# A change to a kernel

A Trainium2 kernel in Tile for eight cores. Each change is traced through the code before it is run; then its result is given, and at the end why.

## The inputs

From the reference program:

~~~python
kernel_name = 'mk_seq_postln_d1_jaxref_r4_f1e456'
_drawn_inputs = setup_float32
def setup_float32(seed: int=0):
    np.random.seed(seed)
    _w = jnp.asarray
    def _L0_attn_setup():
        import jax, jax.numpy as jnp
        import numpy as np
        HIDDEN = 256
        HEADS = 16
        key = jax.random.key(0)
        ks = jax.random.split(key, 7)
        s = 1.0 / np.sqrt(HIDDEN)
        return {'x': jax.random.normal(ks[0], (4, 1024, HIDDEN), dtype=jnp.float32), 'Wq': jax.random.uniform(ks[1], (HIDDEN, HIDDEN), jnp.float32, -s, s), 'bq': jax.random.uniform(ks[2], (HIDDEN,), jnp.float32, -s, s), 'Wk': jax.random.uniform(ks[3], (HIDDEN, HIDDEN), jnp.float32, -s, s), 'bk': jax.random.uniform(ks[4], (HIDDEN,), jnp.float32, -s, s), 'Wv': jax.random.uniform(ks[5], (HIDDEN, HIDDEN), jnp.float32, -s, s), 'bv': jax.random.uniform(ks[6], (HIDDEN,), jnp.float32, -s, s)}
    _L0_attn_in = _L0_attn_setup()
    def _L0_ffn_setup():
        import jax, jax.numpy as jnp
        import numpy as np
        BLOCK = 16
        _GRID = jnp.array([0.0, 0.5, 1.0, 1.5, 2.0, 3.0, 4.0, 6.0], dtype=jnp.float32)
        _MID = jnp.array([0.25, 0.75, 1.25, 1.75, 2.5, 3.5, 5.0], dtype=jnp.float32)
        def fp4_quant_dequant(x):
            shape = x.shape
            xb = x.reshape(shape[:-1] + (shape[-1] // BLOCK, BLOCK))
            scale = jnp.max(jnp.abs(xb), axis=-1, keepdims=True) / 6.0
            scale = jnp.maximum(scale, jnp.float32(1e-12))
            xn = xb / scale
            idx = jnp.searchsorted(_MID, jnp.abs(xn))
            q = _GRID[idx] * jnp.sign(xn) * scale
            return q.reshape(shape)
        def fp4_linear(x, w):
            xq = fp4_quant_dequant(x)
            wq = fp4_quant_dequant(w)
            return jnp.einsum('bsk,nk->bsn', xq, wq)
        key = jax.random.key(0)
        k1, k2, k3, k4 = jax.random.split(key, 4)
        H, I = (256, 704)
        x = jax.random.normal(k1, (4, 1024, H), dtype=jnp.float32)
        w_gate = jax.random.normal(k2, (I, H), dtype=jnp.float32) * 0.02
        w_up = jax.random.normal(k3, (I, H), dtype=jnp.float32) * 0.02
        w_down = jax.random.normal(k4, (H, I), dtype=jnp.float32) * 0.02
        return {'x': x, 'w_gate': w_gate, 'w_up': w_up, 'w_down': w_down}
    _L0_ffn_in = _L0_ffn_setup()
    _d = {'L0_attn_x': _L0_attn_in['x'], 'L0_attn_Wq': _L0_attn_in['Wq'], 'L0_attn_bq': _L0_attn_in['bq'], 'L0_attn_Wk': _L0_attn_in['Wk'], 'L0_attn_bk': _L0_attn_in['bk'], 'L0_attn_Wv': _L0_attn_in['Wv'], 'L0_attn_bv': _L0_attn_in['bv'], 'L0_ffn_w_gate': _L0_ffn_in['w_gate'], 'L0_ffn_w_up': _L0_ffn_in['w_up'], 'L0_ffn_w_down': _L0_ffn_in['w_down']}
    _x0 = _d['L0_attn_x']
    _d['L0_attn_x'] = jax.random.normal(jax.random.fold_in(jax.random.key(0), 1), (8, 512, 256), dtype=_x0.dtype)
    del _x0
    return _d
def setup_float32(seed=0):
    import zlib
    import numpy as np
    out = dict(_drawn_inputs(seed))
    spreads = {}
    factors = {}
    for name, (base, spread) in spreads.items():
        noise = np.random.default_rng([zlib.crc32(name.encode()), seed]).standard_normal(out[name].shape)
        drawn = base * np.exp(spread * noise) if base else spread * noise
        out[name] = jnp.asarray(drawn.astype(out[name].dtype))
    for name, factor in factors.items():
        out[name] = (out[name] * factor).astype(out[name].dtype)
    return out
def setup_inputs():
    return {k: jnp.asarray(v).astype(jnp.bfloat16) for k, v in setup_float32(0).items()}
~~~

## The kernel

This version passes the check below.

~~~python
import math
import concourse.bass as bass
from concourse import mybir
from concourse.masks import make_identity
BF = mybir.dt.bfloat16
F32 = mybir.dt.float32
I16 = mybir.dt.int16
ALU = mybir.AluOpType
ACT = mybir.ActivationFunctionType
AX = mybir.AxisListType
PSUM = bass.MemoryType.PSUM
E = mybir.EngineType
PE, DVE, ACTE, POOL = E.PE, E.DVE, E.Activation, E.Pool
CORES = [list(range(8))]
def input_shard_spec():
    return {
        "L0_attn_x": (("core_a", "core_b", "hbm"), None, None),
        "L0_ffn_w_gate": (("core_a", "core_b", "hbm"), None),
        "L0_ffn_w_up": (("core_a", "core_b", "hbm"), None),
        "L0_ffn_w_down": (("core_a", "core_b", "hbm"), None),
    }
def kernel(tc, ins, outs):
    nc = tc.nc
    out = outs[0]
    x = ins["L0_attn_x"]
    wq, wk, wv = ins["L0_attn_Wq"], ins["L0_attn_Wk"], ins["L0_attn_Wv"]
    bq, bv = ins["L0_attn_bq"], ins["L0_attn_bv"]
    wg, wu, wd = ins["L0_ffn_w_gate"], ins["L0_ffn_w_up"], ins["L0_ffn_w_down"]
    V, S, G, T, SY = nc.vector, nc.scalar, nc.gpsimd, nc.tensor, nc.sync
    with nc.allow_low_precision("bf16 activations"), \
            tc.manual_schedule(engines={PE, DVE, ACTE, POOL}), \
            tc.tile_pool(name="sb", bufs=1) as sb, \
            tc.tile_pool(name="wk", bufs=2) as wkp, \
            tc.tile_pool(name="ps", bufs=4, space=PSUM) as psp:
        def psB(shape, dt, name):
            return psp.tile(shape, dt, name=name, tag="B")
        def psA(shape, dt, name):
            return psp.tile(shape, dt, name=name, tag="A", bufs=2)
        xs = sb.tile([128, 4, 256], BF, name="xs")
        wqs = sb.tile([128, 2, 256], BF, name="wqs")
        wks = sb.tile([128, 2, 256], BF, name="wks")
        wvs = sb.tile([128, 2, 256], BF, name="wvs")
        W = sb.tile([128, 608], BF, name="W")
        bqv = sb.tile([128, 2, 2], BF, name="bqv")
        warm = sb.tile([128, 512], BF, name="warm")
        V.memset(warm[:], 0.0)
        V.memset(W[:, 256:608], 0.0)
        SY.dma_start(out=xs[:], in_=x[0].rearrange("(t p) d -> p t d", p=128))
        SY.dma_start(out=wqs[:], in_=wq.rearrange("(c p) d -> p c d", p=128))
        SY.dma_start(out=wks[:], in_=wk.rearrange("(c p) d -> p c d", p=128))
        SY.dma_start(out=W[0:88, 0:256], in_=wg[:, :])
        SY.dma_start(out=W[88:128, 0:256], in_=wu[0:40, :])
        SY.dma_start(out=W[0:48, 256:512], in_=wu[40:88, :])
        for s in range(2):
            SY.dma_start(out=W[64 + 32 * s:96 + 32 * s, 256:608], in_=wd[:, 352 * s:352 * s + 352])
        SY.dma_start(out=bqv[:, 0, :], in_=bq.rearrange("(c p) -> p c", p=128))
        SY.dma_start(out=wvs[:], in_=wv.rearrange("(c p) d -> p c d", p=128))
        SY.dma_start(out=bqv[:, 1, :], in_=bv.rearrange("(c p) -> p c", p=128))
        S.preload_act_table_set("natural_log_exp_and_others")
        ident = sb.tile([128, 128], BF, name="ident")
        make_identity(nc, ident[:])
        eps = sb.tile([128, 1], F32, name="eps")
        V.memset(eps[:], 1e-5)
        ones = sb.tile([1, 128], BF, name="ones")
        V.memset(ones[:], 1.0)
        bmask = sb.tile([128, 4, 32], BF, name="bmask")
        V.memset(bmask[:], 0.0)
        for j in range(4):
            V.memset(bmask[32 * j:32 * j + 32, j, :], 1.0)
        cen = sb.tile([128, 2, 256], BF, name="cen")
        G.memset(cen[:], -1.0 / 256.0)
        for c in range(2):
            G.tensor_scalar(cen[:, c, 128 * c:128 * c + 128], ident[:], 1.0, -1.0 / 256.0, ALU.mult, ALU.add)
        mine = sb.tile([128, 544], BF, name="mine")
        G.memset(mine[:, 352:544], 0.0)
        pwm = psA([128, 512], F32, "pwm")
        for _ in range(6):
            T.matmul(pwm[:], warm[:, 0:128], warm[:], start=True, stop=True)
        xT = sb.tile([128, 2, 512], BF, name="xT")
        pxT = [psB([128, 512], BF, f"pxT{c}") for c in range(2)]
        for c in range(2):
            for t in range(4):
                T.transpose(pxT[c][:, 128 * t:128 * t + 128], xs[:, t, 128 * c:128 * c + 128], ident[:])
        S.copy(xT[:, 0, :], pxT[0][:])
        V.tensor_copy(xT[:, 1, :], pxT[1][:])
        As = sb.tile([128, 2, 256], BF, name="As")
        pA = psB([128, 2, 256], F32, "pA")
        for c in range(2):
            for e in range(2):
                T.matmul(pA[:, c, :], wqs[:, e, 128 * c:128 * c + 128], wks[:, e, :], start=(e == 0), stop=(e == 1))
        S.copy(As[:, 0, :], pA[:, 0, :])
        V.tensor_copy(As[:, 1, :], pA[:, 1, :])
        pT = psA([128, 2, 512], F32, "pT")
        for c in range(2):
            for k in range(2):
                T.matmul(pT[:, c, :], As[:, k, 128 * c:128 * c + 128], xT[:, k, :], start=(k == 0), stop=(k == 1))
        us = sb.tile([128, 2], F32, name="us")
        pu = psB([128, 2], F32, "pu")
        for c in range(2):
            for e in range(2):
                T.matmul(pu[:, c:c + 1], wks[:, e, 128 * c:128 * c + 128], bqv[:, 0, e:e + 1], start=(e == 0), stop=(e == 1))
        V.tensor_copy(us[:], pu[:])
        Ts = sb.tile([128, 2, 512], BF, name="Ts")
        S.activation(Ts[:, 0, :], pT[:, 0, :], ACT.Identity, bias=us[:, 0:1])
        V.tensor_scalar(Ts[:, 1, :], pT[:, 1, :], us[:, 1:2], None, ALU.add)
        pS = psB([128, 4, 32], F32, "pS")
        for t in range(4):
            for j in range(4):
                r = 128 * t + 32 * j
                for c in range(2):
                    T.matmul(pS[32 * j:32 * j + 32, t, :], Ts[:, c, r:r + 32], xT[:, c, r:r + 32],
                             start=(c == 0), stop=(c == 1), tile_position=(0, 32 * j))
        wvT = sb.tile([128, 2, 256], BF, name="wvT")
        pW = psA([128, 2, 256], F32, "pW")
        for c in range(2):
            for e in range(2):
                T.matmul(pW[:, c, :], wvs[:, e, 128 * c:128 * c + 128], cen[:, e, :], start=(e == 0), stop=(e == 1))
        pb = psB([1, 256], F32, "pb")
        for e in range(2):
            T.matmul(pb[:], bqv[:, 1, e:e + 1], cen[:, e, :], start=(e == 0), stop=(e == 1))
        S.copy(wvT[:], pW[:])
        bvc = sb.tile([1, 256], BF, name="bvc")
        S.copy(bvc[:], pb[:])
        def b3(ap, shape):
            return ap.unsqueeze(2).broadcast_to(shape)
        smax = sb.tile([128, 4], F32, name="smax")
        V.tensor_reduce(smax[:], pS[:], AX.X, ALU.max)
        amW = sb.tile([128, 38], F32, name="amW")
        sd = sb.tile([128, 4, 32], F32, name="sd")
        V.tensor_tensor(sd[:], pS[:], b3(smax[:], [128, 4, 32]), ALU.subtract)
        V.tensor_reduce(amW[:], W[:].rearrange("p (k e) -> p k e", e=16), AX.X, ALU.max, apply_absolute_value=True)
        pe = sb.tile([128, 4, 32], F32, name="pe")
        S.activation(pe[:], sd[:], ACT.Exp)
        ssum = sb.tile([128, 4], F32, name="ssum")
        V.tensor_reduce(ssum[:], pe[:], AX.X, ALU.add)
        sW = sb.tile([128, 38, 2], BF, name="sW")
        V.tensor_scalar(sW[:], b3(amW[:], [128, 38, 2]), 1.0 / 3.0, 2e-12, ALU.mult, ALU.max)
        V.reciprocal(ssum[:], ssum[:])
        rW = sb.tile([128, 38], F32, name="rW")
        V.reciprocal(rW[:], sW[:, :, 0])
        pn = sb.tile([128, 4, 32], BF, name="pn")
        V.tensor_tensor(pn[:], pe[:], b3(ssum[:], [128, 4, 32]), ALU.mult)
        vW = sb.tile([128, 8, 76], BF, name="vW")
        pnT = sb.tile([128, 4, 32], BF, name="pnT")
        V.transpose(pnT[:], pn[:])
        V.tensor_tensor(vW[:].rearrange("p e (k h) -> p e k h", h=2), W[:].rearrange("p (k h e) -> p e k h", h=2, e=8),
                        rW[:].unsqueeze(1).unsqueeze(3).broadcast_to([128, 8, 38, 2]), ALU.mult)
        pt = sb.tile([128, 4, 4, 32], BF, name="pt")
        V.tensor_tensor(pt[:], pnT[:].unsqueeze(2).broadcast_to([128, 4, 4, 32]),
                        bmask[:].unsqueeze(1).broadcast_to([128, 4, 4, 32]), ALU.mult)
        mW = sb.tile([128, 8, 76], I16, name="mW")
        def magic(m, v):
            V.tensor_scalar(m, v.bitcast(I16), 0x7FFF, None, ALU.bitwise_and)
            V.tensor_scalar(m, m.bitcast(BF), 0.75, 64.0, ALU.max, ALU.mult)
        magic(mW[:], vW[:])
        V.tensor_tensor(vW[:], vW[:], mW[:], ALU.add)
        V.tensor_tensor(vW[:], vW[:], mW[:], ALU.subtract)
        qA = sb.tile([128, 8, 32], BF, name="qA")
        qB = sb.tile([128, 8, 44], BF, name="qB")
        sWf = sW[:].rearrange("p k h -> p (k h)")
        V.tensor_tensor(qA[:], vW[:, :, 0:32], sWf[:, 0:32].unsqueeze(1).broadcast_to([128, 8, 32]), ALU.mult)
        qU = sb.tile([48, 8, 32], BF, name="qU")
        V.tensor_tensor(qU[:], vW[0:48, :, 32:64], sWf[0:48, 32:64].unsqueeze(1).broadcast_to([48, 8, 32]), ALU.mult)
        V.tensor_tensor(qB[64:128], vW[64:128, :, 32:76], sWf[64:128, 32:76].unsqueeze(1).broadcast_to([64, 8, 44]), ALU.mult)
        Vs = sb.tile([128, 4, 256], BF, name="Vs")
        for h in range(2):
            pV = psA([128, 2, 256], F32, "pV")
            for i in range(2):
                t = 2 * h + i
                for c in range(2):
                    T.matmul(pV[:, i, :], xT[:, c, 128 * t:128 * t + 128], wvT[:, c, :], start=(c == 0), stop=False)
                T.matmul(pV[:, i, :], ones[:], bvc[:], start=False, stop=True)
            S.copy(Vs[:, 2 * h:2 * h + 2, :], pV[:])
        pY = [psB([128, 2, 256], F32, f"pY{h}") for h in range(2)]
        for h in range(2):
            for i in range(2):
                t = 2 * h + i
                for c in range(2):
                    T.matmul(pY[h][:, i, :], xT[:, c, 128 * t:128 * t + 128], cen[:, c, :], start=(c == 0), stop=False)
                T.matmul(pY[h][:, i, :], pt[:, t].rearrange("p j r -> p (j r)"), Vs[:, t, :], start=False, stop=True)
        pG = psA([128, 2, 176], BF, "pG")
        for c in range(2):
            T.transpose(pG[:, c, 0:128], qA[:, 4 * c:4 * c + 4, :].rearrange("p e k -> p (e k)"), ident[:])
            T.transpose(pG[:, c, 128:176], qU[:, 4 * c:4 * c + 4, :].rearrange("p e k -> p (e k)"), ident[:48, :48])
        V.tensor_copy(mine[:, 0:352].rearrange("p (x e b) -> p x e b", x=4, e=8),
                      pG[:].rearrange("p c (w b e) -> p (c w) e b", w=2, e=8))
        pD = psA([128, 3, 64], BF, "pD")
        qBf = qB[64:128].rearrange("p e b -> p (e b)")
        for ch in range(3):
            n = 128 if ch < 2 else 96
            T.transpose(pD[:n, ch, :], qBf[:, 128 * ch:128 * ch + n], ident[64:128, 64:128])
        V.tensor_copy(mine[:, 352:480], pD[:, 0:2, :].rearrange("p a f -> p (a f)"))
        V.tensor_copy(mine[:96, 480:544], pD[:96, 2, :])
        every = sb.tile([128, 8, 544], BF, name="every")
        with tc.collective(replica_groups=CORES, shared_outs=[every[:]], sems=1) as cc:
            (recv,) = cc.sems
            inc = cc.remote_dma_broadcast_einops(every[:], mine[:], remote_sem=recv, repeat="R p f -> S p R f")
            cc.wait_inc(recv, inc, acquire=[every[:]])
        x1 = sb.tile([128, 4, 8, 32], BF, name="x1")
        xq = sb.tile([128, 4, 8, 32], BF, name="xq")
        xqT = sb.tile([128, 2, 512], BF, name="xqT")
        for h in range(2):
            ssq = wkp.tile([128, 2], F32, name="ssq")
            for i in range(2):
                junk = wkp.tile([128, 256], BF, name="junk")
                S.activation(junk[:], pY[h][:, i, :], ACT.Square, accum_out=ssq[:, i:i + 1])
            am = wkp.tile([128, 2, 16], F32, name="amx")
            V.tensor_reduce(am[:], pY[h][:].rearrange("p t (kb e) -> p t kb e", e=16), AX.X, ALU.max, apply_absolute_value=True)
            rstd = wkp.tile([128, 2], F32, name="rstd")
            S.activation(rstd[:], ssq[:], ACT.Ln, scale=1.0 / 256.0, bias=eps[:])
            S.activation(rstd[:], rstd[:], ACT.Exp, scale=-0.5)
            for i in range(2):
                t = 2 * h + i
                S.activation(x1[:, t].rearrange("p e (k h) -> p e k h", h=2),
                             pY[h][:, i, :].rearrange("p (k h e) -> p e k h", e=8, h=2),
                             ACT.Identity, scale=rstd[:, i:i + 1])
            V.tensor_tensor(am[:], am[:], b3(rstd[:], [128, 2, 16]), ALU.mult)
            s = wkp.tile([128, 2, 32], BF, name="sx")
            s2 = s[:].rearrange("p t (k h) -> p (t k) h", h=2)
            V.tensor_scalar(s2, b3(am[:].rearrange("p t k -> p (t k)"), [128, 32, 2]), 1.0 / 3.0, 2e-12, ALU.mult, ALU.max)
            rr = wkp.tile([128, 32], F32, name="rrx")
            V.reciprocal(rr[:], s2[:, :, 0])
            r = wkp.tile([128, 2, 32], BF, name="rx")
            V.tensor_copy(r[:].rearrange("p t (k h) -> p (t k) h", h=2), b3(rr[:], [128, 32, 2]))
            v = wkp.tile([128, 2, 8, 32], BF, name="vx")
            m = wkp.tile([128, 2, 8, 32], I16, name="mx")
            V.tensor_tensor(v[:], x1[:, 2 * h:2 * h + 2], b3(r[:], [128, 2, 8, 32]), ALU.mult)
            magic(m[:], v[:])
            V.tensor_tensor(v[:], v[:], m[:], ALU.add)
            V.tensor_tensor(v[:], v[:], m[:], ALU.subtract)
            V.tensor_tensor(xq[:, 2 * h:2 * h + 2], v[:], b3(s[:], [128, 2, 8, 32]), ALU.mult)
            pq = psB([128, 2, 256], BF, "pq")
            for i in range(2):
                xf = xq[:, 2 * h + i].rearrange("p e k -> p (e k)")
                for c in range(2):
                    T.transpose(pq[:, c, 128 * i:128 * i + 128], xf[:, 128 * c:128 * c + 128], ident[:])
            if h == 0:
                evac0 = pq
            else:
                S.copy(xqT[:, :, 0:256], evac0[:])
                S.preload_act_table_set("silu_and_others")
                S.copy(xqT[:, :, 256:512], pq[:])
        sg, up, hhs = {}, {}, {}
        def gateup(t):
            for w, store in ((0, sg), (1, up)):
                p = psA([128, 2, 512], F32, "pgu")
                for s in range(2):
                    for c in range(2):
                        o = c * 176 + w * 88
                        T.matmul(p[:, s, 0:352], xqT[:, c, 128 * t:128 * t + 128],
                                 every[:, 4 * s:4 * s + 4, o:o + 88].rearrange("p r (e b) -> p e r b", e=8),
                                 start=(c == 0), stop=(c == 1))
                dst = sb.tile([128, 2, 352], BF, name=f"gu{t}{w}")
                if w == 0:
                    S.activation(dst[:], p[:, :, 0:352], ACT.Silu)
                else:
                    S.copy(dst[:], p[:, :, 0:352])
                store[t] = dst
        SH = [128, 2, 8, 44]
        st8 = {}
        def qa(t, mag):
            hh = wkp.tile(SH, BF, name="hh")
            V.tensor_tensor(hh[:].rearrange("p s e b -> p s (e b)"), sg[t][:], up[t][:], ALU.mult)
            am = wkp.tile([128, 2, 22], F32, name="amh")
            V.tensor_reduce(am[:], hh[:].rearrange("p s e (b h) -> p s b h e", h=2), AX.XY, ALU.max, apply_absolute_value=True)
            s = wkp.tile([128, 2, 44], BF, name="sh")
            s2 = s[:].rearrange("p s (b h) -> p (s b) h", h=2)
            V.tensor_scalar(s2, b3(am[:].rearrange("p s b -> p (s b)"), [128, 44, 2]), 1.0 / 3.0, 2e-12, ALU.mult, ALU.max)
            rr = wkp.tile([128, 44], F32, name="rrh")
            V.reciprocal(rr[:], s2[:, :, 0])
            r = wkp.tile([128, 2, 44], BF, name="rh")
            V.tensor_copy(r[:].rearrange("p s (b h) -> p (s b) h", h=2), b3(rr[:], [128, 44, 2]))
            v = wkp.tile(SH, BF, name="vh")
            m = wkp.tile(SH, I16, name="mh")
            V.tensor_tensor(v[:], hh[:], b3(r[:], SH), ALU.mult)
            if mag == "act":
                sq = wkp.tile(SH, BF, name="sqh")
                S.activation(sq[:], v[:], ACT.Square, scale=math.sqrt(64.0 / 3.0))
                G.tensor_scalar(m[:], sq[:], 128.0 / 3.0, 1.0, ALU.add, ALU.mult)
            else:
                magic(m[:], v[:])
            st8[t] = (v, m, s)
        def qb(t, eng):
            v, m, s = st8[t]
            V.tensor_tensor(v[:], v[:], m[:], ALU.add)
            V.tensor_tensor(v[:], v[:], m[:], ALU.subtract)
            hq = wkp.tile(SH, BF, name="hq")
            eng.tensor_tensor(hq[:], v[:], b3(s[:], SH), ALU.mult)
            hhs[t] = hq
        hTs, p2s, mvs = {}, {}, {}
        def ht(t, eng1):
            pH = psB([128, 2, 3, 128], BF, "pH")
            for s in range(2):
                hf = hhs[t][:, s].rearrange("p e b -> p (e b)")
                for ch in range(3):
                    n = 128 if ch < 2 else 96
                    T.transpose(pH[:n, s, ch, :], hf[:, 128 * ch:128 * ch + n], ident[:])
            hT = wkp.tile([128, 2, 3, 128], BF, name="hT")
            if eng1 is S:
                S.copy(hT[:, :, 0:2, :], pH[:, :, 0:2, :])
                S.copy(hT[:96, :, 2, :], pH[:96, :, 2, :])
            else:
                V.tensor_copy(hT[:, 0, 0:2, :], pH[:, 0, 0:2, :])
                S.copy(hT[:, 1, 0:2, :], pH[:, 1, 0:2, :])
                V.tensor_copy(hT[:96, 0, 2, :], pH[:96, 0, 2, :])
                S.copy(hT[:96, 1, 2, :], pH[:96, 1, 2, :])
            hTs[t] = hT
        def down(t):
            p2 = psB([128, 256], F32, "p2")
            T.matmul(p2[:], ident[:], x1[:, t].rearrange("p e k -> p k e"), start=True, stop=False)
            for s in range(2):
                for ch in range(3):
                    n = 128 if ch < 2 else 96
                    o = 352 + ch * 64 + s * 32
                    T.matmul(p2[:], hTs[t][:n, s, ch, :], every[:n, :, o:o + 32], start=False, stop=(s == 1 and ch == 2))
            p2s[t] = p2
        def stats(t):
            st = wkp.tile([128, 6], F32, name="st2")
            V.bn_stats(st[:], p2s[t][:])
            mv = wkp.tile([128, 2], F32, name="mv2", bufs=4)
            V.bn_aggr(mv[:], st[:])
            mvs[t] = mv
        rsts = {}
        def rs(t):
            rstd = wkp.tile([128, 1], F32, name="rstd2", bufs=4)
            S.activation(rstd[:], mvs[t][:, 1:2], ACT.Ln, bias=eps[:])
            S.activation(rstd[:], rstd[:], ACT.Exp, scale=-0.5)
            rsts[t] = rstd
        def send(t):
            ob = wkp.tile([128, 256], BF, name="ob", bufs=4)
            V.tensor_scalar(ob[:], p2s[t][:], mvs[t][:, 0:1], rsts[t][:, 0:1], ALU.subtract, ALU.mult)
            ga = sb.tile([128, 8, 256], BF, name=f"gath{t}")
            with tc.collective(replica_groups=CORES, shared_outs=[ga[:]], sems=1) as cc:
                (recv,) = cc.sems
                inc = cc.remote_dma_broadcast_einops(ga[:], ob[:], remote_sem=recv, repeat="R p f -> S p R f")
                cc.wait_inc(recv, inc, acquire=[ga[:]])
            SY.dma_start(out=out.rearrange("b (t p) d -> t p b d", p=128)[t], in_=ga[:])
        gateup(0)
        gateup(1)
        qa(0, "act")
        gateup(2)
        qa(1, "act")
        qb(0, G)
        gateup(3)
        S.preload_act_table_set("natural_log_exp_and_others")
        ht(0, S)
        down(0)
        qa(2, "act")
        qb(1, G)
        stats(0)
        rs(0)
        ht(1, S)
        down(1)
        qa(3, "dve")
        send(0)
        qb(2, G)
        stats(1)
        rs(1)
        qb(3, V)
        send(1)
        ht(2, S)
        down(2)
        ht(3, V)
        down(3)
        stats(2)
        rs(2)
        send(2)
        stats(3)
        rs(3)
        send(3)
~~~

## The check

Each version is built for the chip and then run in the instruction-level simulator with its race detector on. The run must end, and the outputs must be finite and agree with the reference within bounds. A version can fail by a data race, a semaphore race, a deadlock, NaN or inf, wrong values, a read of memory that it has not written, or a refusal by the build. The simulator fills memory that was never written with NaN and refuses most reads of bytes that still belong to an earlier tile. Tile gives a tile its slot at its first write; tiles of one tag take their slots in the order in which the code first writes them, while other ready work may be reordered; a deadlock over slots is found when the kernel is built. The race detector takes semaphore waits and drains, with what follows from them, as order. Queue order serves between TensorE's matmuls and transposes, except in the row-tile case below; on another engine it does not order a compute instruction's write after an earlier compute instruction's read, whatever the distance. It also counts as data races, when nothing orders them, two engines on one PSUM bank and 32-partition quadrant, reads included; two matmuls from different row tiles of one tiling mode into one bank and quadrant; and two Pool instructions in which different Q7 cores both read or both write the same 16 partitions, the cores being counted from each operand's start partition. A wait on an engine's compute instruction covers its earlier compute instructions. Most reads of SBUF or PSUM bytes last written under another tensor's name are refused, padding included.

## Change 1, to the kernel above

~~~diff
--- before.py
+++ after.py
@@ -48,12 +48,12 @@
         SY.dma_start(out=xs[:], in_=x[0].rearrange("(t p) d -> p t d", p=128))
         SY.dma_start(out=wqs[:], in_=wq.rearrange("(c p) d -> p c d", p=128))
         SY.dma_start(out=wks[:], in_=wk.rearrange("(c p) d -> p c d", p=128))
+        SY.dma_start(out=bqv[:, 0, :], in_=bq.rearrange("(c p) -> p c", p=128))
         SY.dma_start(out=W[0:88, 0:256], in_=wg[:, :])
         SY.dma_start(out=W[88:128, 0:256], in_=wu[0:40, :])
         SY.dma_start(out=W[0:48, 256:512], in_=wu[40:88, :])
         for s in range(2):
             SY.dma_start(out=W[64 + 32 * s:96 + 32 * s, 256:608], in_=wd[:, 352 * s:352 * s + 352])
-        SY.dma_start(out=bqv[:, 0, :], in_=bq.rearrange("(c p) -> p c", p=128))
         SY.dma_start(out=wvs[:], in_=wv.rearrange("(c p) d -> p c d", p=128))
         SY.dma_start(out=bqv[:, 1, :], in_=bv.rearrange("(c p) -> p c", p=128))
         S.preload_act_table_set("natural_log_exp_and_others")
@@ -73,173 +73,221 @@
             G.tensor_scalar(cen[:, c, 128 * c:128 * c + 128], ident[:], 1.0, -1.0 / 256.0, ALU.mult, ALU.add)
         mine = sb.tile([128, 544], BF, name="mine")
         G.memset(mine[:, 352:544], 0.0)
-        pwm = psA([128, 512], F32, "pwm")
-        for _ in range(6):
-            T.matmul(pwm[:], warm[:, 0:128], warm[:], start=True, stop=True)
-        xT = sb.tile([128, 2, 512], BF, name="xT")
+        def fill(n, w=512):
+            pwm = psB([128, 512], F32, "pwm")
+            for _ in range(n):
+                T.matmul(pwm[:, 0:w], warm[:, 0:128], warm[:, 0:w], start=True, stop=True)
+        fill(5)
+        def b3(ap, shape):
+            return ap.unsqueeze(2).broadcast_to(shape)
+        def magic_bits(m, v):
+            V.tensor_scalar(m, v.bitcast(I16), 0x7FFF, None, ALU.bitwise_and)
+        def magic_scale(m):
+            V.tensor_scalar(m, m.bitcast(BF), 0.75, 64.0, ALU.max, ALU.mult)
+        xT = [sb.tile([128, 512], BF, name=f"xT{c}") for c in range(2)]
         pxT = [psB([128, 512], BF, f"pxT{c}") for c in range(2)]
         for c in range(2):
             for t in range(4):
                 T.transpose(pxT[c][:, 128 * t:128 * t + 128], xs[:, t, 128 * c:128 * c + 128], ident[:])
-        S.copy(xT[:, 0, :], pxT[0][:])
-        V.tensor_copy(xT[:, 1, :], pxT[1][:])
-        As = sb.tile([128, 2, 256], BF, name="As")
-        pA = psB([128, 2, 256], F32, "pA")
+        S.copy(xT[0][:], pxT[0][:])
+        V.tensor_copy(xT[1][:], pxT[1][:])
+        As = [sb.tile([128, 256], BF, name=f"As{c}") for c in range(2)]
+        pA = [psB([128, 256], F32, f"pA{c}") for c in range(2)]
         for c in range(2):
             for e in range(2):
-                T.matmul(pA[:, c, :], wqs[:, e, 128 * c:128 * c + 128], wks[:, e, :], start=(e == 0), stop=(e == 1))
-        S.copy(As[:, 0, :], pA[:, 0, :])
-        V.tensor_copy(As[:, 1, :], pA[:, 1, :])
-        pT = psA([128, 2, 512], F32, "pT")
-        for c in range(2):
-            for k in range(2):
-                T.matmul(pT[:, c, :], As[:, k, 128 * c:128 * c + 128], xT[:, k, :], start=(k == 0), stop=(k == 1))
+                T.matmul(pA[c][:], wqs[:, e, 128 * c:128 * c + 128], wks[:, e, :], start=(e == 0), stop=(e == 1))
+        S.copy(As[0][:], pA[0][:])
+        V.tensor_copy(As[1][:], pA[1][:])
         us = sb.tile([128, 2], F32, name="us")
         pu = psB([128, 2], F32, "pu")
         for c in range(2):
             for e in range(2):
                 T.matmul(pu[:, c:c + 1], wks[:, e, 128 * c:128 * c + 128], bqv[:, 0, e:e + 1], start=(e == 0), stop=(e == 1))
-        V.tensor_copy(us[:], pu[:])
-        Ts = sb.tile([128, 2, 512], BF, name="Ts")
-        S.activation(Ts[:, 0, :], pT[:, 0, :], ACT.Identity, bias=us[:, 0:1])
-        V.tensor_scalar(Ts[:, 1, :], pT[:, 1, :], us[:, 1:2], None, ALU.add)
+        S.copy(us[:], pu[:])
+        pT = [psB([128, 512], F32, f"pT{c}") for c in range(2)]
+        for c in range(2):
+            for k in range(2):
+                T.matmul(pT[c][:], As[k][:, 128 * c:128 * c + 128], xT[k][:], start=(k == 0), stop=(k == 1))
+        amW = sb.tile([128, 38], F32, name="amW")
+        V.tensor_reduce(amW[:], W[:].rearrange("p (k e) -> p k e", e=16), AX.X, ALU.max, apply_absolute_value=True)
+        Ts = [sb.tile([128, 512], BF, name=f"Ts{c}") for c in range(2)]
+        S.activation(Ts[0][:], pT[0][:], ACT.Identity, bias=us[:, 0:1])
+        V.tensor_scalar(Ts[1][:], pT[1][:], us[:, 1:2], None, ALU.add)
+        pY = [psA([128, 2, 512], F32, f"pY{h}")[:, :, 0:256] for h in range(2)]
+        def resid(h):
+            for i in range(2):
+                t = 2 * h + i
+                for c in range(2):
+                    T.matmul(pY[h][:, i, :], xT[c][:, 128 * t:128 * t + 128], cen[:, c, :], start=(c == 0), stop=False)
+        wvT = sb.tile([128, 2, 256], BF, name="wvT")
+        pW = psB([128, 2, 256], F32, "pW")
+        for c in range(2):
+            for e in range(2):
+                T.matmul(pW[:, c, :], wvs[:, e, 128 * c:128 * c + 128], cen[:, e, :], start=(e == 0), stop=(e == 1))
+        S.copy(wvT[:], pW[:])
         pS = psB([128, 4, 32], F32, "pS")
         for t in range(4):
             for j in range(4):
                 r = 128 * t + 32 * j
                 for c in range(2):
-                    T.matmul(pS[32 * j:32 * j + 32, t, :], Ts[:, c, r:r + 32], xT[:, c, r:r + 32],
+                    T.matmul(pS[32 * j:32 * j + 32, t, :], Ts[c][:, r:r + 32], xT[c][:, r:r + 32],
                              start=(c == 0), stop=(c == 1), tile_position=(0, 32 * j))
-        wvT = sb.tile([128, 2, 256], BF, name="wvT")
-        pW = psA([128, 2, 256], F32, "pW")
-        for c in range(2):
-            for e in range(2):
-                T.matmul(pW[:, c, :], wvs[:, e, 128 * c:128 * c + 128], cen[:, e, :], start=(e == 0), stop=(e == 1))
         pb = psB([1, 256], F32, "pb")
         for e in range(2):
             T.matmul(pb[:], bqv[:, 1, e:e + 1], cen[:, e, :], start=(e == 0), stop=(e == 1))
-        S.copy(wvT[:], pW[:])
         bvc = sb.tile([1, 256], BF, name="bvc")
         S.copy(bvc[:], pb[:])
-        def b3(ap, shape):
-            return ap.unsqueeze(2).broadcast_to(shape)
+        Vs = sb.tile([128, 4, 256], BF, name="Vs")
+        pVs = []
+        for h in range(2):
+            pV = psB([128, 2, 256], F32, "pV")
+            for i in range(2):
+                t = 2 * h + i
+                for c in range(2):
+                    T.matmul(pV[:, i, :], xT[c][:, 128 * t:128 * t + 128], wvT[:, c, :], start=(c == 0), stop=False)
+                T.matmul(pV[:, i, :], ones[:], bvc[:], start=False, stop=True)
+            pVs.append(pV)
+            resid(h)
+        sW = sb.tile([128, 38, 2], BF, name="sW")
+        V.tensor_scalar(sW[:], b3(amW[:], [128, 38, 2]), 1.0 / 3.0, 2e-12, ALU.mult, ALU.max)
+        rW = sb.tile([128, 38], F32, name="rW")
+        V.reciprocal(rW[:], sW[:, :, 0])
         smax = sb.tile([128, 4], F32, name="smax")
         V.tensor_reduce(smax[:], pS[:], AX.X, ALU.max)
-        amW = sb.tile([128, 38], F32, name="amW")
         sd = sb.tile([128, 4, 32], F32, name="sd")
         V.tensor_tensor(sd[:], pS[:], b3(smax[:], [128, 4, 32]), ALU.subtract)
-        V.tensor_reduce(amW[:], W[:].rearrange("p (k e) -> p k e", e=16), AX.X, ALU.max, apply_absolute_value=True)
         pe = sb.tile([128, 4, 32], F32, name="pe")
         S.activation(pe[:], sd[:], ACT.Exp)
+        vW = sb.tile([128, 8, 76], BF, name="vW")
+        V.tensor_tensor(vW[:].rearrange("p e (k h) -> p e k h", h=2), W[:].rearrange("p (k h e) -> p e k h", h=2, e=8),
+                        rW[:].unsqueeze(1).unsqueeze(3).broadcast_to([128, 8, 38, 2]), ALU.mult)
+        S.copy(Vs[:, 0:2, :], pVs[0][:])
+        S.copy(Vs[:, 2:4, :], pVs[1][:])
         ssum = sb.tile([128, 4], F32, name="ssum")
         V.tensor_reduce(ssum[:], pe[:], AX.X, ALU.add)
-        sW = sb.tile([128, 38, 2], BF, name="sW")
-        V.tensor_scalar(sW[:], b3(amW[:], [128, 38, 2]), 1.0 / 3.0, 2e-12, ALU.mult, ALU.max)
+        mW = sb.tile([128, 8, 76], I16, name="mW")
+        magic_bits(mW[:], vW[:])
         V.reciprocal(ssum[:], ssum[:])
-        rW = sb.tile([128, 38], F32, name="rW")
-        V.reciprocal(rW[:], sW[:, :, 0])
+        magic_scale(mW[:])
         pn = sb.tile([128, 4, 32], BF, name="pn")
         V.tensor_tensor(pn[:], pe[:], b3(ssum[:], [128, 4, 32]), ALU.mult)
-        vW = sb.tile([128, 8, 76], BF, name="vW")
+        V.tensor_tensor(vW[:], vW[:], mW[:], ALU.add)
         pnT = sb.tile([128, 4, 32], BF, name="pnT")
         V.transpose(pnT[:], pn[:])
-        V.tensor_tensor(vW[:].rearrange("p e (k h) -> p e k h", h=2), W[:].rearrange("p (k h e) -> p e k h", h=2, e=8),
-                        rW[:].unsqueeze(1).unsqueeze(3).broadcast_to([128, 8, 38, 2]), ALU.mult)
+        V.tensor_tensor(vW[:], vW[:], mW[:], ALU.subtract)
         pt = sb.tile([128, 4, 4, 32], BF, name="pt")
         V.tensor_tensor(pt[:], pnT[:].unsqueeze(2).broadcast_to([128, 4, 4, 32]),
                         bmask[:].unsqueeze(1).broadcast_to([128, 4, 4, 32]), ALU.mult)
-        mW = sb.tile([128, 8, 76], I16, name="mW")
-        def magic(m, v):
-            V.tensor_scalar(m, v.bitcast(I16), 0x7FFF, None, ALU.bitwise_and)
-            V.tensor_scalar(m, m.bitcast(BF), 0.75, 64.0, ALU.max, ALU.mult)
-        magic(mW[:], vW[:])
-        V.tensor_tensor(vW[:], vW[:], mW[:], ALU.add)
-        V.tensor_tensor(vW[:], vW[:], mW[:], ALU.subtract)
         qA = sb.tile([128, 8, 32], BF, name="qA")
+        qU = sb.tile([48, 8, 32], BF, name="qU")
         qB = sb.tile([128, 8, 44], BF, name="qB")
         sWf = sW[:].rearrange("p k h -> p (k h)")
         V.tensor_tensor(qA[:], vW[:, :, 0:32], sWf[:, 0:32].unsqueeze(1).broadcast_to([128, 8, 32]), ALU.mult)
-        qU = sb.tile([48, 8, 32], BF, name="qU")
         V.tensor_tensor(qU[:], vW[0:48, :, 32:64], sWf[0:48, 32:64].unsqueeze(1).broadcast_to([48, 8, 32]), ALU.mult)
         V.tensor_tensor(qB[64:128], vW[64:128, :, 32:76], sWf[64:128, 32:76].unsqueeze(1).broadcast_to([64, 8, 44]), ALU.mult)
-        Vs = sb.tile([128, 4, 256], BF, name="Vs")
         for h in range(2):
-            pV = psA([128, 2, 256], F32, "pV")
             for i in range(2):
                 t = 2 * h + i
-                for c in range(2):
-                    T.matmul(pV[:, i, :], xT[:, c, 128 * t:128 * t + 128], wvT[:, c, :], start=(c == 0), stop=False)
-                T.matmul(pV[:, i, :], ones[:], bvc[:], start=False, stop=True)
-            S.copy(Vs[:, 2 * h:2 * h + 2, :], pV[:])
-        pY = [psB([128, 2, 256], F32, f"pY{h}") for h in range(2)]
-        for h in range(2):
-            for i in range(2):
-                t = 2 * h + i
-                for c in range(2):
-                    T.matmul(pY[h][:, i, :], xT[:, c, 128 * t:128 * t + 128], cen[:, c, :], start=(c == 0), stop=False)
                 T.matmul(pY[h][:, i, :], pt[:, t].rearrange("p j r -> p (j r)"), Vs[:, t, :], start=False, stop=True)
-        pG = psA([128, 2, 176], BF, "pG")
+        pG = psB([128, 2, 176], BF, "pG")
         for c in range(2):
             T.transpose(pG[:, c, 0:128], qA[:, 4 * c:4 * c + 4, :].rearrange("p e k -> p (e k)"), ident[:])
             T.transpose(pG[:, c, 128:176], qU[:, 4 * c:4 * c + 4, :].rearrange("p e k -> p (e k)"), ident[:48, :48])
-        V.tensor_copy(mine[:, 0:352].rearrange("p (x e b) -> p x e b", x=4, e=8),
-                      pG[:].rearrange("p c (w b e) -> p (c w) e b", w=2, e=8))
-        pD = psA([128, 3, 64], BF, "pD")
+        pD = psB([128, 3, 64], BF, "pD")
         qBf = qB[64:128].rearrange("p e b -> p (e b)")
         for ch in range(3):
             n = 128 if ch < 2 else 96
             T.transpose(pD[:n, ch, :], qBf[:, 128 * ch:128 * ch + n], ident[64:128, 64:128])
-        V.tensor_copy(mine[:, 352:480], pD[:, 0:2, :].rearrange("p a f -> p (a f)"))
-        V.tensor_copy(mine[:96, 480:544], pD[:96, 2, :])
+        def mine_evac():
+            V.tensor_copy(mine[:, 0:352].rearrange("p (x e b) -> p x e b", x=4, e=8),
+                          pG[:].rearrange("p c (w b e) -> p (c w) e b", w=2, e=8))
+            V.tensor_copy(mine[:, 352:480], pD[:, 0:2, :].rearrange("p a f -> p (a f)"))
+            V.tensor_copy(mine[:96, 480:544], pD[:96, 2, :])
         every = sb.tile([128, 8, 544], BF, name="every")
-        with tc.collective(replica_groups=CORES, shared_outs=[every[:]], sems=1) as cc:
-            (recv,) = cc.sems
-            inc = cc.remote_dma_broadcast_einops(every[:], mine[:], remote_sem=recv, repeat="R p f -> S p R f")
-            cc.wait_inc(recv, inc, acquire=[every[:]])
+        def gather():
+            with tc.collective(replica_groups=CORES, shared_outs=[every[:]], sems=1) as cc:
+                (recv,) = cc.sems
+                inc = cc.remote_dma_broadcast_einops(every[:], mine[:], remote_sem=recv, repeat="R p f -> S p R f")
+                cc.wait_inc(recv, inc, acquire=[every[:]])
         x1 = sb.tile([128, 4, 8, 32], BF, name="x1")
         xq = sb.tile([128, 4, 8, 32], BF, name="xq")
-        xqT = sb.tile([128, 2, 512], BF, name="xqT")
-        for h in range(2):
-            ssq = wkp.tile([128, 2], F32, name="ssq")
+        xqT = [sb.tile([128, 2, 256], BF, name=f"xqT{h}") for h in range(2)]
+        ssq, rstd, am, sx, rr, rx, vx, mx, pq = ([None, None] for _ in range(9))
+        def ln_sq(h):
+            ssq[h] = sb.tile([128, 2], F32, name=f"ssq{h}")
             for i in range(2):
                 junk = wkp.tile([128, 256], BF, name="junk")
-                S.activation(junk[:], pY[h][:, i, :], ACT.Square, accum_out=ssq[:, i:i + 1])
-            am = wkp.tile([128, 2, 16], F32, name="amx")
-            V.tensor_reduce(am[:], pY[h][:].rearrange("p t (kb e) -> p t kb e", e=16), AX.X, ALU.max, apply_absolute_value=True)
-            rstd = wkp.tile([128, 2], F32, name="rstd")
-            S.activation(rstd[:], ssq[:], ACT.Ln, scale=1.0 / 256.0, bias=eps[:])
-            S.activation(rstd[:], rstd[:], ACT.Exp, scale=-0.5)
+                S.activation(junk[:], pY[h][:, i, :], ACT.Square, accum_out=ssq[h][:, i:i + 1])
+        def ln_rs(h):
+            rstd[h] = sb.tile([128, 2], F32, name=f"rstd{h}")
+            S.activation(rstd[h][:], ssq[h][:], ACT.Ln, scale=1.0 / 256.0, bias=eps[:])
+            S.activation(rstd[h][:], rstd[h][:], ACT.Exp, scale=-0.5)
+        def ln_amax(h):
+            am[h] = sb.tile([128, 2, 16], F32, name=f"amx{h}")
+            V.tensor_reduce(am[h][:], pY[h].rearrange("p t (kb e) -> p t kb e", e=16), AX.X, ALU.max,
+                            apply_absolute_value=True)
+        def ln_x1(h):
             for i in range(2):
                 t = 2 * h + i
                 S.activation(x1[:, t].rearrange("p e (k h) -> p e k h", h=2),
                              pY[h][:, i, :].rearrange("p (k h e) -> p e k h", e=8, h=2),
-                             ACT.Identity, scale=rstd[:, i:i + 1])
-            V.tensor_tensor(am[:], am[:], b3(rstd[:], [128, 2, 16]), ALU.mult)
-            s = wkp.tile([128, 2, 32], BF, name="sx")
-            s2 = s[:].rearrange("p t (k h) -> p (t k) h", h=2)
-            V.tensor_scalar(s2, b3(am[:].rearrange("p t k -> p (t k)"), [128, 32, 2]), 1.0 / 3.0, 2e-12, ALU.mult, ALU.max)
-            rr = wkp.tile([128, 32], F32, name="rrx")
-            V.reciprocal(rr[:], s2[:, :, 0])
-            r = wkp.tile([128, 2, 32], BF, name="rx")
-            V.tensor_copy(r[:].rearrange("p t (k h) -> p (t k) h", h=2), b3(rr[:], [128, 32, 2]))
-            v = wkp.tile([128, 2, 8, 32], BF, name="vx")
-            m = wkp.tile([128, 2, 8, 32], I16, name="mx")
-            V.tensor_tensor(v[:], x1[:, 2 * h:2 * h + 2], b3(r[:], [128, 2, 8, 32]), ALU.mult)
-            magic(m[:], v[:])
-            V.tensor_tensor(v[:], v[:], m[:], ALU.add)
-            V.tensor_tensor(v[:], v[:], m[:], ALU.subtract)
-            V.tensor_tensor(xq[:, 2 * h:2 * h + 2], v[:], b3(s[:], [128, 2, 8, 32]), ALU.mult)
-            pq = psB([128, 2, 256], BF, "pq")
+                             ACT.Identity, scale=rstd[h][:, i:i + 1])
+        def xsteps(h):
+            sx[h] = sb.tile([128, 2, 32], BF, name=f"sx{h}")
+            rr[h] = sb.tile([128, 32], F32, name=f"rrx{h}")
+            rx[h] = sb.tile([128, 2, 32], BF, name=f"rx{h}")
+            vx[h] = sb.tile([128, 2, 8, 32], BF, name=f"vx{h}")
+            mx[h] = sb.tile([128, 2, 8, 32], I16, name=f"mx{h}")
+            s2 = sx[h][:].rearrange("p t (k h) -> p (t k) h", h=2)
+            v, m = vx[h][:], mx[h][:]
+            return [
+                lambda: V.tensor_tensor(am[h][:], am[h][:], b3(rstd[h][:], [128, 2, 16]), ALU.mult),
+                lambda: V.tensor_scalar(s2, b3(am[h][:].rearrange("p t k -> p (t k)"), [128, 32, 2]), 1.0 / 3.0, 2e-12,
+                                        ALU.mult, ALU.max),
+                lambda: V.reciprocal(rr[h][:], s2[:, :, 0]),
+                lambda: V.tensor_copy(rx[h][:].rearrange("p t (k h) -> p (t k) h", h=2), b3(rr[h][:], [128, 32, 2])),
+                lambda: V.tensor_tensor(v, x1[:, 2 * h:2 * h + 2], b3(rx[h][:], [128, 2, 8, 32]), ALU.mult),
+                lambda: magic_bits(m, v),
+                lambda: magic_scale(m),
+                lambda: V.tensor_tensor(v, v, m, ALU.add),
+                lambda: V.tensor_tensor(v, v, m, ALU.subtract),
+                lambda: V.tensor_tensor(xq[:, 2 * h:2 * h + 2], v, b3(sx[h][:], [128, 2, 8, 32]), ALU.mult),
+            ]
+        def xtrans(h):
+            pq[h] = psB([128, 2, 256], BF, "pq")
             for i in range(2):
                 xf = xq[:, 2 * h + i].rearrange("p e k -> p (e k)")
                 for c in range(2):
-                    T.transpose(pq[:, c, 128 * i:128 * i + 128], xf[:, 128 * c:128 * c + 128], ident[:])
-            if h == 0:
-                evac0 = pq
-            else:
-                S.copy(xqT[:, :, 0:256], evac0[:])
-                S.preload_act_table_set("silu_and_others")
-                S.copy(xqT[:, :, 256:512], pq[:])
+                    T.transpose(pq[h][:, c, 128 * i:128 * i + 128], xf[:, 128 * c:128 * c + 128], ident[:])
+        ln_sq(0)
+        ln_amax(0)
+        mine_evac()
+        gather()
+        ln_rs(0)
+        ln_sq(1)
+        ln_x1(0)
+        ln_rs(1)
+        x0, x1s = xsteps(0), xsteps(1)
+        for k in range(4):
+            x0[k]()
+        ln_amax(1)
+        ln_x1(1)
+        x0[4]()
+        x1s[0]()
+        x0[5]()
+        x1s[1]()
+        x0[6]()
+        x1s[2]()
+        x0[7]()
+        x1s[3]()
+        x0[8]()
+        x0[9]()
+        fill(6)
+        xtrans(0)
+        S.preload_act_table_set("silu_and_others")
+        S.copy(xqT[0][:], pq[0][:])
+        for k in range(4, 10):
+            x1s[k]()
         sg, up, hhs = {}, {}, {}
         def gateup(t):
             for w, store in ((0, sg), (1, up)):
@@ -247,7 +295,7 @@
                 for s in range(2):
                     for c in range(2):
                         o = c * 176 + w * 88
-                        T.matmul(p[:, s, 0:352], xqT[:, c, 128 * t:128 * t + 128],
+                        T.matmul(p[:, s, 0:352], xqT[t // 2][:, c, 128 * (t % 2):128 * (t % 2) + 128],
                                  every[:, 4 * s:4 * s + 4, o:o + 88].rearrange("p r (e b) -> p e r b", e=8),
                                  start=(c == 0), stop=(c == 1))
                 dst = sb.tile([128, 2, 352], BF, name=f"gu{t}{w}")
@@ -260,33 +308,45 @@
         st8 = {}
         def qa(t, mag):
             hh = wkp.tile(SH, BF, name="hh")
-            V.tensor_tensor(hh[:].rearrange("p s e b -> p s (e b)"), sg[t][:], up[t][:], ALU.mult)
             am = wkp.tile([128, 2, 22], F32, name="amh")
-            V.tensor_reduce(am[:], hh[:].rearrange("p s e (b h) -> p s b h e", h=2), AX.XY, ALU.max, apply_absolute_value=True)
             s = wkp.tile([128, 2, 44], BF, name="sh")
             s2 = s[:].rearrange("p s (b h) -> p (s b) h", h=2)
-            V.tensor_scalar(s2, b3(am[:].rearrange("p s b -> p (s b)"), [128, 44, 2]), 1.0 / 3.0, 2e-12, ALU.mult, ALU.max)
             rr = wkp.tile([128, 44], F32, name="rrh")
-            V.reciprocal(rr[:], s2[:, :, 0])
             r = wkp.tile([128, 2, 44], BF, name="rh")
-            V.tensor_copy(r[:].rearrange("p s (b h) -> p (s b) h", h=2), b3(rr[:], [128, 44, 2]))
             v = wkp.tile(SH, BF, name="vh")
             m = wkp.tile(SH, I16, name="mh")
-            V.tensor_tensor(v[:], hh[:], b3(r[:], SH), ALU.mult)
+            st8[t] = (v, m, s)
+            ops = [
+                lambda: V.tensor_tensor(hh[:].rearrange("p s e b -> p s (e b)"), sg[t][:], up[t][:], ALU.mult),
+                lambda: V.tensor_reduce(am[:], hh[:].rearrange("p s e (b h) -> p s b h e", h=2), AX.XY, ALU.max,
+                                        apply_absolute_value=True),
+                lambda: V.tensor_scalar(s2, b3(am[:].rearrange("p s b -> p (s b)"), [128, 44, 2]), 1.0 / 3.0, 2e-12,
+                                        ALU.mult, ALU.max),
+                lambda: V.reciprocal(rr[:], s2[:, :, 0]),
+                lambda: V.tensor_copy(r[:].rearrange("p s (b h) -> p (s b) h", h=2), b3(rr[:], [128, 44, 2])),
+                lambda: V.tensor_tensor(v[:], hh[:], b3(r[:], SH), ALU.mult),
+            ]
             if mag == "act":
-                sq = wkp.tile(SH, BF, name="sqh")
-                S.activation(sq[:], v[:], ACT.Square, scale=math.sqrt(64.0 / 3.0))
-                G.tensor_scalar(m[:], sq[:], 128.0 / 3.0, 1.0, ALU.add, ALU.mult)
+                def sq():
+                    q = wkp.tile(SH, BF, name="sqh")
+                    S.activation(q[:], v[:], ACT.Square, scale=math.sqrt(64.0 / 3.0))
+                    G.tensor_scalar(m[:], q[:], 128.0 / 3.0, 1.0, ALU.add, ALU.mult)
+                ops.append(sq)
             else:
-                magic(m[:], v[:])
-            st8[t] = (v, m, s)
+                ops += [lambda: magic_bits(m[:], v[:]), lambda: magic_scale(m[:])]
+            return ops
         def qb(t, eng):
             v, m, s = st8[t]
-            V.tensor_tensor(v[:], v[:], m[:], ALU.add)
-            V.tensor_tensor(v[:], v[:], m[:], ALU.subtract)
             hq = wkp.tile(SH, BF, name="hq")
-            eng.tensor_tensor(hq[:], v[:], b3(s[:], SH), ALU.mult)
             hhs[t] = hq
+            return [
+                lambda: V.tensor_tensor(v[:], v[:], m[:], ALU.add),
+                lambda: V.tensor_tensor(v[:], v[:], m[:], ALU.subtract),
+                lambda: eng.tensor_tensor(hq[:], v[:], b3(s[:], SH), ALU.mult),
+            ]
+        def run(ops):
+            for o in ops:
+                o()
         hTs, p2s, mvs = {}, {}, {}
         def ht(t, eng1):
             pH = psB([128, 2, 3, 128], BF, "pH")
@@ -336,30 +396,40 @@
                 cc.wait_inc(recv, inc, acquire=[ga[:]])
             SY.dma_start(out=out.rearrange("b (t p) d -> t p b d", p=128)[t], in_=ga[:])
         gateup(0)
+        xtrans(1)
+        V.tensor_copy(xqT[1][:], pq[1][:])
         gateup(1)
-        qa(0, "act")
         gateup(2)
-        qa(1, "act")
-        qb(0, G)
+        a0 = qa(0, "act")
+        run(a0)
+        a1 = qa(1, "act")
+        run(a1)
         gateup(3)
         S.preload_act_table_set("natural_log_exp_and_others")
+        def mix(a, b):
+            a[0]()
+            b[0]()
+            a[1]()
+            b[1]()
+            a[2]()
+            b[2]()
+            run(a[3:])
+        mix(qa(2, "act"), qb(0, G))
         ht(0, S)
         down(0)
-        qa(2, "act")
-        qb(1, G)
+        mix(qa(3, "dve"), qb(1, G))
+        ht(1, S)
+        down(1)
+        run(qb(2, G))
         stats(0)
         rs(0)
-        ht(1, S)
-        down(1)
-        qa(3, "dve")
+        ht(2, S)
+        down(2)
+        run(qb(3, V))
         send(0)
-        qb(2, G)
         stats(1)
         rs(1)
-        qb(3, V)
         send(1)
-        ht(2, S)
-        down(2)
         ht(3, V)
         down(3)
         stats(2)
~~~

### Trace

1. The hunks in order.
 - DMA: the load of `bqv[:, 0, :]` moves ahead of the W loads.
 - `pwm` moves from tag A to tag B inside `fill`. `magic` is split into `magic_bits` and `magic_scale`.
 - `xT`, `As`, `pA`, `pT`, `Ts` become pairs of tiles; `pT`, `pW`, `pV`, `pG`, `pD` move to tag B. `us` is copied by ScalarE. `amW` is reduced earlier.
 - `pY` becomes two tag A tiles [128,2,512] F32, sliced to `0:256`; `resid` opens their accumulation and a later loop closes it.
 - `mine_evac`, `gather` and the LN chain become functions, interleaved by half; their temporaries move to `sb` with one name per half; `xqT` becomes a pair.
 - `gateup` indexes `xqT[t // 2]`.
 - `qa` and `qb` return lists of closures; `mix` interleaves them; the tail order of `ht`, `down`, `stats`, `send` changes.

2. PSUM space. Tag A: 2 slots × 4096 bytes = 4 banks, the size already set by `pT` and `pgu`. Tag B: 4 slots × 2048 = 4 banks. The largest B tiles are `pwm`, `pT`, `pW`, `pV` at 2048 bytes; `pH` has 2·3·128·2 = 1536. The total is 8 banks, exactly full.

3. Do the open groups in `pY` clear each other's written bits? `T.matmul(pY[h][:, i, :], xT[c]..., start=(c == 0), stop=False)` for i=0, then i=1, and only much later `start=False, stop=True`. By the Trainium skill's PSUM page, a first matmul clears the whole 2 KiB bank on its quadrants. In the old layout [128,2,256], i=0 and i=1 shared a bank and this split would lose the i=0 partial. The new tile has 512 F32 between i=0 and i=1, so i=1 starts at byte 2048, the next bank. Four groups (h,i) sit in four banks; `pV`, `pG`, `pD` use the other four. The final matmul at (h,i) accumulates on the bits left set. `pV` has i=0 and i=1 in one bank, but each group there runs to `stop=True` before the next start. Closed by the 512-wide declaration.

4. Tag A slots. First writes: `pY0`, `pY1`, then `pgu` (0,w0), (0,w1), and so on. `pgu` (0,w0) needs `pY0` free: its last reader is `ln_x1(0)`. (0,w1) needs `pY1`: `ln_amax(1)` and `ln_x1(1)`. All precede `gateup(0)` and none reads a `gateup` result. Later `pgu` tiles wait only on `S.activation` or `S.copy` of the tile two before. No cycle.

5. Tag B first writes in order: 0 pwm, 1 pxT0, 2 pxT1, 3 pA0, 4 pA1, 5 pu, 6 pT0, 7 pT1, 8 pW, 9 pS, 10 pb, 11 pV0, 12 pV1, 13 pG, 14 pD, 15 pwm, 16 pq0, 17 pq1, 18 pH0, 19 p2_0, 20 pH1, 21 p2_1, 22 pH2, 23 p2_2, 24 pH3, 25 p2_3. With the strict reading that n needs n−4:
 - 4 needs only PE's fill; 5 the ScalarE copy of `xT[0]`; 6 the VectorE copy of `xT[1]`; 7 and 8 the `As` copies.
 - 9 needs `S.copy(us[:], pu[:])`; 10 `Ts[0]`; 11 `Ts[1]`; 12 `S.copy(wvT[:], pW[:])`.
 - 13 needs `sd`; 14 `bvc`; 15 and 16 the two `Vs` copies; 17 and 18 `mine_evac`.
 None of those readers depends on the tile waiting for it.

6. The queues around 8 to 14. ScalarE: `Ts[0]`, `wvT`, `bvc`, `pe`, `Vs` twice. VectorE: `amW`, `Ts[1]`, `sW`, `rW`, `smax`, `sd`, `vW`, `ssum` and on to `qB`. PE: `pT`, `pW`, `pS`, `pb`, `pV0`, `resid(0)`, `pV1`, `resid(1)`, the `pY` closes. `amW` waits for W's loads only. `bvc` waits for `pb`, which follows `pS`, which needs `Ts`. `pe` waits for `sd`. The closes need `pt`, from `pe`, and `Vs`. Every edge points forward.

7. Tail of tag B. `p2_0` lives until `send(0)`, now after `down(2)`. Could PE block? Tile 23 (`p2_2`) at worst waits for `send(0)`'s `V.tensor_scalar`. VectorE before that: `qb(2)`, `stats(0)`, `qb(3, V)`. `hq(3)` needs `hq(1)` free, read by `ht(1)`, earlier on PE. `rs(0)` stands on ScalarE before the `ht(2, S)` copies. None needs `p2_2`. Tile 25 needs `p2_1`, released by `send(1)`, written before `ht(3, V)`. It closes.

8. `mix` and the two-slot tags: does `sh` deadlock? `mix(qa(2, "act"), qb(0, G))` runs a0 b0 a1 b1 a2 b2. a2 first writes `sh(2)` and needs `sh(0)`, whose last reader is b2, written one line later. b2 is `eng.tensor_tensor(hq[:], v[:], b3(s[:], SH), ALU.mult)` with eng = G, so it is not queued behind a2 on VectorE. b2 needs `v(0)` from b1, which is before a2 on VectorE, and `hq(0)`, a fresh slot. Pool's earlier items are the `m` of `qa(0)` and `qa(1)`, fed by the `sq` of both, already issued. So Pool can finish b2, then a2 starts. Had eng been V, the queue would have closed a cycle.

9. The second mix, `qa(3, "dve")` with `qb(1, G)`: `sh(3)` needs `sh(1)`, read by b2 on Pool. Pool first has `m(2)`, which needs `sq(2)` on ScalarE, which needs `v(2)` from the first mix. ScalarE reaches `sq(2)` after `gateup(3)` and the preload, before the `ht(0)` copies. `m(2)` needs `mh(0)`, last read by b1 of the first mix. `hq(1)` has a free slot. Closed. `vh(2)` and `vh(3)` are written at a5, after b2 in program order. `hh`, `amh`, `rrh`, `rh` have readers only within their own `qa`. `hq(2)` needs `ht(0)`, already issued; `hT(2)` needs `down(0)`.

10. LN interleaving. Names: nine variables take nine pairs. `x1s[0]` reads `am[1]` and `rstd[1]`, set by `ln_amax(1)` and `ln_rs(1)` above it; `x0[4]` reads `x1[:, 0:2]` from `ln_x1(0)`. ScalarE and VectorE both read the `pY` banks. The detector counts reads, but both go through one tensor per h, whose same-bank accesses Tile serializes. The resulting order (`ln_sq(0)`, `ln_amax(0)`, `ln_x1(0)`; `ln_sq(1)`, `ln_amax(1)`, `ln_x1(1)`) follows both queues.

11. `gather` follows `mine_evac`, and `mine[96:128, 480:544]` is still the Pool memset under `mine`. PE reaches `every` only in `gateup(0)`. `xtrans(1)` comes after it, `xqT[1]` is copied before `gateup(2)`, and `gateup(1)` has t // 2 = 0. Column offsets 128·(t % 2) are 0 or 128 within 256. Closed.

12. Activation tables. The last Ln/Exp of the LN is `ln_rs(1)`, before the silu preload; every Silu precedes the preload back after `gateup(3)`. The `Square` of `qa(0)` and `qa(1)` runs under the silu set and that of `qa(2)` under the other; the compiler places a load where a function is missing, by the Trainium skill's ScalarE page. Values cannot move by this.

13. Operands. PSUM reads are by ScalarE and VectorE only; Pool sees `q`, `v`, `s` in SBUF. `us` is F32 and serves as bias. `pD` reads `[:96, 2, :]`, the rows the 96-wide transpose writes. `bqv` halves are each loaded before use. The SBUF growth is a few KiB, far from the limit.

14. Forecast: the arithmetic is unchanged and every wait points backwards along the queues. The riskiest new access is a2's write of `sh(2)` before `sh(0)`'s last read, closed by that read being on Pool; next is the split `pY` group, closed by one bank per (h,i). The version should pass.

Verdict before the run: it passes the check (chance of passing: 85 in 100).

### Result

The version passed the check.

## Why change 1 passed

A near version deadlocked:

~~~text
concourse.bass_interp.DeadlockException: Deadlock detected!
Tile pY1_197 (needed by I-262, InstMatmult from kernel.py::121) is waiting for a slot of tag 'A' of pool 'ps' (bufs=2); all of that tag's slots are held by pY0_196, pwm_147.
If the tiles on a line above must be live at the same time, raise bufs= for their tag or give some of them another tag.
Core 0, ins I-263, InstMatmult from kernel.py::121 deadlocked waiting for instruction I-262, InstMatmult from kernel.py::121 to start in instruction I-263
Core 0, ins I-264, InstMatmult from kernel.py::121 deadlocked waiting for instruction I-263, InstMatmult from kernel.py::121 to start in instruction I-264
[cut]
~~~

From that version to this one:

~~~diff
--- before.py
+++ after.py
@@ -74,6 +74,6 @@
         mine = sb.tile([128, 544], BF, name="mine")
         G.memset(mine[:, 352:544], 0.0)
-        pwm = psA([128, 512], F32, "pwm")
         def fill(n, w=512):
+            pwm = psB([128, 512], F32, "pwm")
             for _ in range(n):
                 T.matmul(pwm[:, 0:w], warm[:, 0:128], warm[:, 0:w], start=True, stop=True)
@@ -114,11 +114,10 @@
         S.activation(Ts[0][:], pT[0][:], ACT.Identity, bias=us[:, 0:1])
         V.tensor_scalar(Ts[1][:], pT[1][:], us[:, 1:2], None, ALU.add)
-        pY = [psA([128, 2, 256], F32, f"pY{h}") for h in range(2)]
+        pY = [psA([128, 2, 512], F32, f"pY{h}")[:, :, 0:256] for h in range(2)]
         def resid(h):
             for i in range(2):
                 t = 2 * h + i
                 for c in range(2):
-                    T.matmul(pY[h][:, i, :], xT[c][:, 128 * t:128 * t + 128], cen[:, c, :],
-                             start=(c == 0), stop=False, skip_group_check=True)
+                    T.matmul(pY[h][:, i, :], xT[c][:, 128 * t:128 * t + 128], cen[:, c, :], start=(c == 0), stop=False)
         wvT = sb.tile([128, 2, 256], BF, name="wvT")
         pW = psB([128, 2, 256], F32, "pW")
@@ -190,6 +189,5 @@
             for i in range(2):
                 t = 2 * h + i
-                T.matmul(pY[h][:, i, :], pt[:, t].rearrange("p j r -> p (j r)"), Vs[:, t, :], start=False, stop=True,
-                         skip_group_check=True)
+                T.matmul(pY[h][:, i, :], pt[:, t].rearrange("p j r -> p (j r)"), Vs[:, t, :], start=False, stop=True)
         pG = psB([128, 2, 176], BF, "pG")
         for c in range(2):
@@ -227,5 +225,5 @@
         def ln_amax(h):
             am[h] = sb.tile([128, 2, 16], F32, name=f"amx{h}")
-            V.tensor_reduce(am[h][:], pY[h][:].rearrange("p t (kb e) -> p t kb e", e=16), AX.X, ALU.max,
+            V.tensor_reduce(am[h][:], pY[h].rearrange("p t (kb e) -> p t kb e", e=16), AX.X, ALU.max,
                             apply_absolute_value=True)
         def ln_x1(h):
~~~

The easiest place to break was the life of `pY`. `resid` opens four accumulation groups. The two of h=0 stay open across the second `pV`'s matmuls, and all four stay open past the softmax and weight quantization lines from `sW` to `qB`, until `start=False, stop=True`.

Two lines keep this right. `pY = [psA([128, 2, 512], F32, f"pY{h}")[:, :, 0:256] for h in range(2)]` puts each (h, i) at its own 2048-byte bank. The Trainium skill's PSUM page says a first matmul clears the written bits of the whole bank on its quadrants, so i=1 cannot clear i=0. And `pwm = psB([128, 512], F32, "pwm")` inside `fill` leaves tag A's two slots to `pY0` and `pY1`.

The near version had `pwm = psA([128, 512], F32, "pwm")` outside `fill`: one tile, still to be written by `fill(6)`, which stands after the LN work. The message says tag A's slots were held by `pY0_196` and `pwm_147` while `pY1_197` waited. `pwm` could not be released before the later fill, and that fill is behind the blocked matmul on TensorE: a cycle, found while building, so nothing reached a chip.

The near version's [128, 2, 256] `pY` with `skip_group_check=True` would also have put two open groups in one bank and lost the i=0 residual (not run; the deadlock came first).

The trace in hindsight. The forecast was right. Step 3 closed the bank risk and steps 4 and 5 the slot risk; step 4 listed tag A's first writes as `pY0`, `pY1`, then `pgu`, which is what the near version lacked.

Step 14 is false: "every wait points backwards along the queues". In each `mix`, a2 waits for b2, written one line later, as steps 8 and 9 themselves found; it closes because b2 is on Pool.

Two smaller slips change nothing. Step 13's SBUF growth of "a few KiB" is none: the LN temporaries had two slots each in `wkp` and now have one tile per half in `sb`, and the split tiles keep their total size. Step 1 has the temporaries move to `sb`, but `junk` stays in `wkp`.

Recounted: 4 × 2048 and 2 × 4096 bytes fill 8 banks; 2·3·128·2 = 1536; 26 tag B tiles, 0 to 25, in the stated order.

Step 10 rests on Tile's same-bank serialization; the pass settles that here, and the slot doubts of steps 7 to 9.

To carry over. When accumulation groups are opened early and closed late, check that each open group has its own bank and quadrants, and that the tiles of the same tag which are used again on the same queue after the waiting tile's first write leave that tile a slot. `pY0` is used again after `pY1`'s first write and does no harm with two slots; `pwm` as well was one tile too many.
